# Narrow attention: where the Pool engine waits for the prepared batch while staging V pairs

A Trainium2 kernel in raw Bass, reviewed for correctness before it was run.

## The reference

~~~python
import numpy as np
import jax
import jax.numpy as jnp
def _softmax(x, axis=-1):
    return jax.nn.softmax(x, axis=axis)
def _gelu(x):
    return jax.nn.gelu(x, approximate=True)
def _silu(x):
    return jax.nn.silu(x)
def _sigmoid(x):
    return jax.nn.sigmoid(x)
def _layernorm(x, axis=-1, eps=1e-05):
    m = jnp.mean(x, axis=axis, keepdims=True)
    v = jnp.var(x, axis=axis, keepdims=True)
    return (x - m) / jnp.sqrt(v + eps)
def _scatter_add(tgt, idx, src, axis=0):
    return tgt.at[idx].add(src)
def _segment_sum(src, seg, n):
    return jax.ops.segment_sum(src, seg, n)
kernel_name = 'mk_flamingo_gated_d2_seqx_r8_6dcc77'
def setup_inputs(seed: int=0):
    np.random.seed(seed)
    _w = jnp.asarray
    def _rec_inputs():
        import jax
        import jax.numpy as jnp
        _rk = jax.random.key(seed)
        x = -0.000125 + 0.9999 * jax.random.normal(jax.random.fold_in(_rk, 1), (8, 256, 128), jnp.float32)
        _lenS = 256 - jax.random.randint(jax.random.fold_in(_rk, 7), (8,), 0, max(1, 256 // 4) + 1, jnp.int32)
        _lenS2 = 1601 - jax.random.randint(jax.random.fold_in(_rk, 8), (8,), 0, max(1, 1601 // 4) + 1, jnp.int32)
        _ctx_768P = jax.random.normal(jax.random.fold_in(_rk, 11), (8, 16, 96), jnp.float32)
        _ctx_768c = jax.random.dirichlet(jax.random.fold_in(_rk, 511), 0.3 * jnp.ones((16,), jnp.float32), (8, 1601))
        _ctx_768t = jnp.einsum('bsk,bkd->bsd', _ctx_768c, _ctx_768P)
        _ctx_768t = _ctx_768t * jax.lax.rsqrt(jnp.mean(jnp.square(_ctx_768t)) + 1e-12) * 0.953939
        ctx_768 = 0.00272024 + 0.999456 * (_ctx_768t + 0.3 * jax.random.normal(jax.random.fold_in(_rk, 611), (8, 1601, 96), jnp.float32))
        _g = jax.random.normal(jax.random.fold_in(_rk, 9001), (2, 2), jnp.float32)
        _g = jnp.sign(_g) * jnp.maximum(jnp.abs(_g), 1.0) + (_g == 0) * 1.0
        g_xattn = _g[0]
        g_ffn = _g[1]
        return (x, ctx_768, g_xattn, g_ffn)
    x, ctx_768, g_xattn, g_ffn = _rec_inputs()
    def _L0_xattn_setup():
        import jax, jax.numpy as jnp
        import numpy as np
        B, N, M = (8, 512, 77)
        Q_DIM, CTX_DIM = (128, 96)
        H, D = (16, 64)
        INNER = H * D
        key = jax.random.key(seed)
        ks = jax.random.split(key, 7)
        x = jax.random.normal(ks[0], (B, N, Q_DIM), dtype=jnp.float32)
        context = jax.random.normal(ks[1], (B, M, CTX_DIM), dtype=jnp.float32)
        Wq = jax.random.normal(ks[2], (Q_DIM, INNER), dtype=jnp.float32) * Q_DIM ** (-0.5)
        Wk = jax.random.normal(ks[3], (CTX_DIM, INNER), dtype=jnp.float32) * CTX_DIM ** (-0.5)
        Wv = jax.random.normal(ks[4], (CTX_DIM, INNER), dtype=jnp.float32) * CTX_DIM ** (-0.5)
        Wo = jax.random.normal(ks[5], (INNER, Q_DIM), dtype=jnp.float32) * INNER ** (-0.5)
        bo = jax.random.normal(ks[6], (Q_DIM,), dtype=jnp.float32) * 0.01
        return {'x': x, 'context': context, 'Wq': Wq, 'Wk': Wk, 'Wv': Wv, 'Wo': Wo, 'bo': bo}
    _L0_xattn_all = _L0_xattn_setup()
    _L0_xattn_in = {k: v for k, v in _L0_xattn_all.items() if k in ('Wq', 'Wk', 'Wv', 'Wo', 'bo')}
    del _L0_xattn_all
    def _L0_ffn_setup():
        import jax, jax.numpy as jnp
        import numpy as np
        NQ, NK, H, DH = (128, 64, 8, 64)
        key = jax.random.key(seed)
        ks = jax.random.split(key, 8)
        b, n, d, g = (4, 512, 128, 4)
        di = H * DH
        s = lambda fan: 1.0 / np.sqrt(fan)
        return {'x': jax.random.normal(ks[0], (b, n, d), jnp.float32), 'w_qr': jax.random.normal(ks[1], (g, d), jnp.float32) * s(d), 'w_kvr': jax.random.normal(ks[2], (g, d), jnp.float32) * s(d), 'w_q': jax.random.normal(ks[3], (g, di, d), jnp.float32) * s(d), 'w_kv': jax.random.normal(ks[4], (g, 2 * di, d), jnp.float32) * s(d), 'w_out': jax.random.normal(ks[5], (g, d, di), jnp.float32) * s(di), 'null_kv': jax.random.normal(ks[6], (2, g, H, 1, DH), jnp.float32), 'null_token': jax.random.normal(ks[7], (1, 1, d), jnp.float32)}
    _L0_ffn_all = _L0_ffn_setup()
    _L0_ffn_in = {k: v for k, v in _L0_ffn_all.items() if k in ('w_qr', 'w_kvr', 'w_q', 'w_kv', 'w_out', 'null_kv', 'null_token')}
    del _L0_ffn_all
    def _L1_xattn_setup():
        import jax, jax.numpy as jnp
        import numpy as np
        N_HEADS = 16
        key = jax.random.key(seed)
        ks = jax.random.split(key, 8)
        b, l, m = (8, 128, 128)
        d_embed, d_cross = (128, 96)
        s_q = 1.0 / np.sqrt(d_embed)
        s_kv = 1.0 / np.sqrt(d_cross)
        return {'x': jax.random.normal(ks[0], (b, l, d_embed), jnp.float32), 'y': jax.random.normal(ks[1], (b, m, d_cross), jnp.float32), 'Wq': jax.random.normal(ks[2], (d_embed, d_embed), jnp.float32) * s_q, 'bq': jax.random.normal(ks[3], (d_embed,), jnp.float32) * 0.01, 'Wkv': jax.random.normal(ks[4], (2 * d_embed, d_cross), jnp.float32) * s_kv, 'bkv': jax.random.normal(ks[5], (2 * d_embed,), jnp.float32) * 0.01, 'Wo': jax.random.normal(ks[6], (d_embed, d_embed), jnp.float32) * s_q, 'bo': jax.random.normal(ks[7], (d_embed,), jnp.float32) * 0.01}
    _L1_xattn_all = _L1_xattn_setup()
    _L1_xattn_in = {k: v for k, v in _L1_xattn_all.items() if k in ('Wq', 'bq', 'Wkv', 'bkv', 'Wo', 'bo')}
    del _L1_xattn_all
    def _L1_ffn_setup():
        import jax, jax.numpy as jnp
        import numpy as np
        D = 128
        E = 12
        HS = 2 * D
        HR = 3 * D
        TAU = 1.5
        def _geglu(h):
            a, g = jnp.split(h, 2, axis=-1)
            return a * jax.nn.gelu(g, approximate=False)
        key = jax.random.key(seed)
        ks = jax.random.split(key, 12)
        def xavier(k, shape):
            fan_in, fan_out = (shape[-2], shape[-1])
            lim = jnp.sqrt(6.0 / (fan_in + fan_out))
            return jax.random.uniform(k, shape, jnp.float32, -lim, lim)
        x = jax.random.normal(ks[0], (2, 128, D), jnp.float32)
        Ws1 = xavier(ks[1], (D, 2 * HS))
        bs1 = jnp.zeros((2 * HS,), jnp.float32)
        Ws2 = xavier(ks[2], (HS, D))
        bs2 = jnp.zeros((D,), jnp.float32)
        We1 = xavier(ks[3], (E, D, 2 * HR))
        be1 = jnp.zeros((E, 2 * HR), jnp.float32)
        We2 = xavier(ks[4], (E, HR, D))
        be2 = jnp.zeros((E, D), jnp.float32)
        Wr = xavier(ks[5], (D, E))
        br = jnp.zeros((E,), jnp.float32)
        return {'x': x, 'Ws1': Ws1, 'bs1': bs1, 'Ws2': Ws2, 'bs2': bs2, 'We1': We1, 'be1': be1, 'We2': We2, 'be2': be2, 'Wr': Wr, 'br': br}
    _L1_ffn_all = _L1_ffn_setup()
    _L1_ffn_in = {k: v for k, v in _L1_ffn_all.items() if k in ('Ws1', 'bs1', 'Ws2', 'bs2', 'We1', 'be1', 'We2', 'be2', 'Wr', 'br')}
    del _L1_ffn_all
    return {'x': x, 'ctx_768': ctx_768, 'g_xattn': g_xattn, 'g_ffn': g_ffn, 'L0_xattn_Wq': _L0_xattn_in['Wq'], 'L0_xattn_Wk': _L0_xattn_in['Wk'], 'L0_xattn_Wv': _L0_xattn_in['Wv'], 'L0_xattn_Wo': _L0_xattn_in['Wo'], 'L0_xattn_bo': _L0_xattn_in['bo'], 'L0_ffn_w_qr': _L0_ffn_in['w_qr'], 'L0_ffn_w_kvr': _L0_ffn_in['w_kvr'], 'L0_ffn_w_q': _L0_ffn_in['w_q'], 'L0_ffn_w_kv': _L0_ffn_in['w_kv'], 'L0_ffn_w_out': _L0_ffn_in['w_out'], 'L0_ffn_null_kv': _L0_ffn_in['null_kv'], 'L0_ffn_null_token': _L0_ffn_in['null_token'], 'L1_xattn_Wq': _L1_xattn_in['Wq'], 'L1_xattn_bq': _L1_xattn_in['bq'], 'L1_xattn_Wkv': _L1_xattn_in['Wkv'], 'L1_xattn_bkv': _L1_xattn_in['bkv'], 'L1_xattn_Wo': _L1_xattn_in['Wo'], 'L1_xattn_bo': _L1_xattn_in['bo'], 'L1_ffn_Ws1': _L1_ffn_in['Ws1'], 'L1_ffn_bs1': _L1_ffn_in['bs1'], 'L1_ffn_Ws2': _L1_ffn_in['Ws2'], 'L1_ffn_bs2': _L1_ffn_in['bs2'], 'L1_ffn_We1': _L1_ffn_in['We1'], 'L1_ffn_be1': _L1_ffn_in['be1'], 'L1_ffn_We2': _L1_ffn_in['We2'], 'L1_ffn_be2': _L1_ffn_in['be2'], 'L1_ffn_Wr': _L1_ffn_in['Wr'], 'L1_ffn_br': _L1_ffn_in['br']}
def reference(x, ctx_768, g_xattn, g_ffn, L0_xattn_Wq, L0_xattn_Wk, L0_xattn_Wv, L0_xattn_Wo, L0_xattn_bo, L0_ffn_w_qr, L0_ffn_w_kvr, L0_ffn_w_q, L0_ffn_w_kv, L0_ffn_w_out, L0_ffn_null_kv, L0_ffn_null_token, L1_xattn_Wq, L1_xattn_bq, L1_xattn_Wkv, L1_xattn_bkv, L1_xattn_Wo, L1_xattn_bo, L1_ffn_Ws1, L1_ffn_bs1, L1_ffn_Ws2, L1_ffn_bs2, L1_ffn_We1, L1_ffn_be1, L1_ffn_We2, L1_ffn_be2, L1_ffn_Wr, L1_ffn_br):
    import jax
    import jax.numpy as jnp
    def _L0_xattn_ref(x, context, Wq, Wk, Wv, Wo, bo):
        import jax, jax.numpy as jnp
        import numpy as np
        B, N, M = (8, 512, 77)
        Q_DIM, CTX_DIM = (128, 96)
        H, D = (16, 64)
        INNER = H * D
        scale = D ** (-0.5)
        def heads(t):
            b, s, _ = t.shape
            return t.reshape(b, s, H, D).transpose(0, 2, 1, 3)
        q = heads(x @ Wq)
        k = heads(context @ Wk)
        v = heads(context @ Wv)
        scores = jnp.einsum('bhid,bhjd->bhij', q, k) * scale
        attn = jax.nn.softmax(scores, axis=-1)
        out = jnp.einsum('bhij,bhjd->bhid', attn, v)
        out = out.transpose(0, 2, 1, 3).reshape(x.shape[0], x.shape[1], INNER)
        return out @ Wo + bo
    def _L0_ffn_ref(x, w_qr, w_kvr, w_q, w_kv, w_out, null_kv, null_token):
        import jax, jax.numpy as jnp
        import numpy as np
        NQ, NK, H, DH = (128, 64, 8, 64)
        b, n, d = x.shape
        g = w_qr.shape[0]
        bidx = jnp.arange(b)[:, None, None]
        q_logits = jnp.einsum('bnd,gd->bgn', x, w_qr)
        q_top, q_idx = jax.lax.top_k(q_logits, NQ)
        q_scores = jax.nn.sigmoid(q_top)[..., None]
        queries = x[bidx, q_idx]
        kv_logits = jnp.einsum('bnd,gd->bgn', x, w_kvr)
        kv_top, kv_idx = jax.lax.top_k(kv_logits, NK)
        kv_scores = jax.nn.sigmoid(kv_top)[:, :, None, :, None]
        key_values = x[bidx, kv_idx]
        q = jnp.einsum('bgnd,ged->bgne', queries, w_q)
        kv = jnp.einsum('bgnd,ged->bgne', key_values, w_kv)
        k, v = jnp.split(kv, 2, axis=-1)
        heads = lambda t: t.reshape(b, g, -1, H, DH).transpose(0, 1, 3, 2, 4)
        q, k, v = (heads(q), heads(k), heads(v))
        v = v * kv_scores
        nk = jnp.broadcast_to(null_kv[0][None], (b, g, H, 1, DH))
        nv = jnp.broadcast_to(null_kv[1][None], (b, g, H, 1, DH))
        k = jnp.concatenate([nk, k], axis=-2)
        v = jnp.concatenate([nv, v], axis=-2)
        attn = jax.nn.softmax(jnp.einsum('bghid,bghjd->bghij', q, k) * DH ** (-0.5), axis=-1)
        o = jnp.einsum('bghij,bghjd->bghid', attn, v)
        o = o.transpose(0, 1, 3, 2, 4).reshape(b, g, NQ, H * DH)
        o = jnp.einsum('bgne,gde->bgnd', o, w_out)
        o = o * q_scores
        flat_idx = q_idx.reshape(b, g * NQ)
        flat_o = o.reshape(b, g * NQ, d)
        b2 = jnp.arange(b)[:, None]
        summed = jnp.zeros_like(x).at[b2, flat_idx].add(flat_o)
        counts = jnp.zeros((b, n), x.dtype).at[b2, flat_idx].add(1.0)[..., None]
        meaned = summed / jnp.clip(counts, 1e-05)
        return jnp.where(counts > 0, meaned, null_token)
    def _L1_xattn_ref(x, y, Wq, bq, Wkv, bkv, Wo, bo):
        import jax, jax.numpy as jnp
        import numpy as np
        N_HEADS = 16
        b, l, d = x.shape
        m = y.shape[1]
        h = N_HEADS
        dh = d // h
        q = (jnp.einsum('bld,ed->ble', x, Wq) + bq).reshape(b, l, h, dh)
        kv = (jnp.einsum('bmc,ec->bme', y, Wkv) + bkv).reshape(b, m, h, 2 * dh)
        k, v = (kv[..., :dh], kv[..., dh:])
        scale = 1.0 / jnp.sqrt(jnp.asarray(dh, x.dtype))
        att = jax.nn.softmax(jnp.einsum('blhd,bmhd->blmh', q, k) * scale, axis=2)
        out = jnp.einsum('blmh,bmhd->blhd', att, v).reshape(b, l, d)
        return jnp.einsum('bld,ed->ble', out, Wo) + bo
    def _L1_ffn_ref(x, Ws1, bs1, Ws2, bs2, We1, be1, We2, be2, Wr, br):
        import jax, jax.numpy as jnp
        import numpy as np
        D = 128
        E = 12
        HS = 2 * D
        HR = 3 * D
        TAU = 1.5
        def _geglu(h):
            a, g = jnp.split(h, 2, axis=-1)
            return a * jax.nn.gelu(g, approximate=False)
        B, T, Dm = x.shape
        xf = x.reshape(-1, Dm)
        ys = _geglu(xf @ Ws1 + bs1) @ Ws2 + bs2
        logits = (xf @ Wr + br) / TAU
        top_val, top_idx = jax.lax.top_k(logits, 2)
        top_w = jax.nn.softmax(top_val, axis=-1)
        onehot = jax.nn.one_hot(top_idx, E, dtype=x.dtype)
        w = jnp.einsum('nke,nk->ne', onehot, top_w)
        h = jnp.einsum('nd,edh->enh', xf, We1) + be1[:, None, :]
        act = _geglu(h)
        yE = jnp.einsum('enh,ehd->end', act, We2) + be2[:, None, :]
        yr = jnp.einsum('end,ne->nd', yE, w)
        return (ys + yr).reshape(B, T, Dm)
    x = x + jnp.tanh(g_xattn[0]) * _L0_xattn_ref(_layernorm(x, axis=-1), ctx_768, L0_xattn_Wq, L0_xattn_Wk, L0_xattn_Wv, L0_xattn_Wo, L0_xattn_bo)
    x = x + jnp.tanh(g_ffn[0]) * _L0_ffn_ref(_layernorm(x, axis=-1), L0_ffn_w_qr, L0_ffn_w_kvr, L0_ffn_w_q, L0_ffn_w_kv, L0_ffn_w_out, L0_ffn_null_kv, L0_ffn_null_token)
    x = x + jnp.tanh(g_xattn[1]) * _L1_xattn_ref(_layernorm(x, axis=-1), ctx_768, L1_xattn_Wq, L1_xattn_bq, L1_xattn_Wkv, L1_xattn_bkv, L1_xattn_Wo, L1_xattn_bo)
    x = x + jnp.tanh(g_ffn[1]) * _L1_ffn_ref(_layernorm(x, axis=-1), L1_ffn_Ws1, L1_ffn_bs1, L1_ffn_Ws2, L1_ffn_bs2, L1_ffn_We1, L1_ffn_be1, L1_ffn_We2, L1_ffn_be2, L1_ffn_Wr, L1_ffn_br)
    return x
_drawn_inputs = setup_inputs
def setup_inputs(seed=0):
    import zlib
    import numpy as np
    out = dict(_drawn_inputs(seed))
    spreads = {'g_ffn': (-1.0, 0.6),
     'L1_ffn_bs1': (0.0, 0.1),
     'L1_ffn_bs2': (0.0, 0.1),
     'L1_ffn_be1': (0.0, 0.296),
     'L1_ffn_be2': (0.0, 0.1),
     'L1_ffn_br': (0.0, 0.282)}
    factors = {'L0_xattn_bo': 3.7,
     'L0_ffn_null_kv': 4.596,
     'L1_xattn_bq': 25.601,
     'L1_xattn_bkv': 4.556,
     'L1_xattn_bo': 4.507}
    for name, (base, spread) in spreads.items():
        noise = np.random.default_rng([zlib.crc32(name.encode()), seed]).standard_normal(out[name].shape)
        drawn = base * np.exp(spread * noise) if base else spread * noise
        out[name] = jnp.asarray(drawn.astype(out[name].dtype))
    for name, factor in factors.items():
        out[name] = (out[name] * factor).astype(out[name].dtype)
    return out
~~~

## The kernel before

This version passed the check below.

Parts that the change does not touch are left out, as marked.

~~~python
from contextlib import ExitStack
import concourse.bass as bass
from concourse import mybir
P = 128
F32 = mybir.dt.float32
F16 = mybir.dt.float16
ALU = mybir.AluOpType
ACT = mybir.ActivationFunctionType
AX_X = mybir.AxisListType.X
NB, S, D = 8, 256, 128
NT = NB * S // P
TB = S // P
C, T = 96, 1601
C1 = C + 1
H = 16
NP = H // 2
KT = (T + P - 1) // P
KLAST = T - (KT - 1) * P
E0 = 64
EPS = 1e-5
SPLIT = 64.0
UNSPLIT = 1.0 / (SPLIT * SPLIT)
CHUNK = [(0, 401), (401, 400), (801, 400), (1201, 400)]
NC = len(CHUNK)
UNITS = H * TB
# ... lines 26 to 34 left out
class Pool_:
    def __init__(self, nc, ctx, tag):
        self.nc, self.ctx, self.tag = nc, ctx, tag
    def sb(self, name, shape, dt=F32):
        return self.ctx.enter_context(self.nc.sbuf_tensor(f"{self.tag}_{name}", shape, dt))
    def ps(self, name, shape, dt=F32):
        return self.ctx.enter_context(self.nc.psum_tensor(f"{self.tag}_{name}", shape, dt))
    def sem(self, name):
        return self.ctx.enter_context(self.nc.semaphore(f"{self.tag}_{name}"))
# ... lines 44 to 94 left out
def wide_setup(nc, A, wide_M, wide_VO, gate):
    HB = 4
# ... lines 97 to 135 left out
RING = 3
PRING = 4
PAIR = 2 * S
# ... lines 139 to 159 left out
def wide_attention(nc, A, x, xnT, wide_M, wide_VO, bias, ident):
    MAXIMA = 2 * TB * NC
    FIRST = NP + NP * MAXIMA + 1
    BATCH = NP + NP * MAXIMA + 1 + TB * NP
# ... lines 164 to 441 left out
G, NQ, NK, HR, E = 4, 128, 64, 8, 64
KK = NK + 1
CH = HR * E // P
def routed_attention(nc, A, x, xn, xnT, null, gate, ident):
    with ExitStack() as ctx:
# ... lines 447 to 473 left out
        V = m.sb("V", [KK, 2, HR * E])
# ... lines 475 to 480 left out
        PT = m.sb("PT", [KK, 2, CH, S])
# ... lines 482 to 531 left out
        with nc.Block() as block:
# ... lines 533 to 713 left out
            def _(dve):
                FIRST_STEPS = 13
                BATCH_STEPS = G * (2 * TB + FIRST_STEPS + 4) + 4 + 2 * TB
# ... lines 717 to 741 left out
                    dve.wait_ge(exk_done, s + 1)
                    c.step(dve.tensor_scalar(exk[:, par:par + 1], exk[:, par:par + 1], 1.0, None, ALU.add))
                    dve.reciprocal(kvs[:, par:par + 1], exk[:, par:par + 1]).then_inc(kvs_done, 1)
                def null_key(b, g, par):
                    s = b * G + g
                    dve.wait_ge(k_kept, s + 1)
                    dve.wait_ge(v_kept, s + 1)
                    dve.tensor_copy(V[NK:KK, par, :], nv[NK:KK, g, :])
                    dve.tensor_copy(kT[:, par, :, NK:KK], nk[:, g, :, None]).then_inc(null_in, 1)
                def first():
                    c = Chain(dve, own)
                    dve.wait_ge(const, 3)
                    dve.wait_ge(w_in, 16 * 7)
                    route(c, 0, 0, 0)
                    weigh(c, 0, 0, 0)
                    null_key(0, 0, 0)
                    assert c.n == FIRST_STEPS, c.n
                def step(b, g, has_next):
                    s = b * G + g
                    par = g % 2
                    nb, ng = following(b, g)
                    if g == 0:
                        step.chain = Chain(dve, own, FIRST_STEPS + BATCH_STEPS * b)
                    c = step.chain
                    for i in range(TB):
                        dve.wait_ge(s_full, TB * s + i + 1)
                        v = pS[:, :, 0:CH * KK].rearrange("p e (c k) -> p e c k", c=CH)
                        c.step(dve.tensor_reduce(m8[:, i], v, AX_X, ALU.max))
                        dve.tensor_tensor(Pr[:, i], v, m8[:, i, :, :, None].to_broadcast([P, 2, CH, KK]),
                                          ALU.subtract).then_inc(s_kept, 1)
                    if has_next:
                        route(c, nb, ng, 1 - par)
                    for i in range(TB):
                        dve.wait_ge(e_done, TB * s + i + 1)
                        c.step(dve.tensor_reduce(m8[:, i], Pr[:, i], AX_X, ALU.add))
                        dve.reciprocal(r8[:, i], m8[:, i]).then_inc(r_done, 1)
                    if has_next:
                        weigh(c, nb, ng, 1 - par)
                    c.step(dve.tensor_scalar(exq[:, par, :], exq[:, par, :], 1.0, None, ALU.add))
                    c.step(dve.reciprocal(exq[:, par, :], exq[:, par, :]))
                    c.step(dve.tensor_tensor(qs[:, par, :], exq[:, par, :], mask[:, par, :], ALU.mult))
                    if g == 0:
                        c.step(dve.tensor_copy(cnt[:, :], mask[:, par, :]))
                    else:
                        c.step(dve.tensor_tensor(cnt[:, :], cnt[:, :], mask[:, par, :], ALU.add))
                    for i in range(TB):
                        dve.wait_ge(t_odd, TB * s + i + 1)
                        dve.tensor_copy(PT[:, 1, :, i * P:(i + 1) * P],
                                        pA[0:KK, :].rearrange("p (c q) -> p c q", c=CH)).then_inc(odd_kept, 1)
                    if has_next:
                        null_key(nb, ng, 1 - par)
                    dve.wait_ge(y_full, s + 1)
                    dve.wait_ge(y_kept, TB * s)
                    for i in range(TB):
                        y = pV[:, i * P:(i + 1) * P]
                        if g == 0:
                            dve.tensor_scalar(summed[:, i, :], y, qs[:, par, i:i + 1], None,
                                              ALU.mult).then_inc(y_kept, 1)
                        else:
                            dve.scalar_tensor_tensor(summed[:, i, :], y, qs[:, par, i:i + 1], summed[:, i, :],
                                                     ALU.mult, ALU.add).then_inc(y_kept, 1)
                    if g == G - 1:
                        c.step(dve.tensor_scalar(inv[:, :], cnt[:, :], 1e-5, None, ALU.max))
                        c.step(dve.reciprocal(inv[:, :], inv[:, :]))
                        c.step(dve.tensor_scalar(inv[:, :], inv[:, :], gate, None, ALU.mult))
                        c.step(dve.tensor_scalar(none[:, :], cnt[:, :], 0.0, None, ALU.is_equal))
                        dve.wait_ge(y_kept, TB * (s + 1))
                        for i in range(TB):
                            xt = x[:, TB * b + i, :]
                            c.step(dve.scalar_tensor_tensor(xt, summed[:, i, :], inv[:, i:i + 1], xt,
                                                            ALU.mult, ALU.add))
                            c.step(dve.scalar_tensor_tensor(xt, null, none[:, i:i + 1], xt, ALU.mult, ALU.add))
                        if has_next:
                            assert c.n == BATCH_STEPS, c.n
                steps(dve, step, first)
def routed_layouts(n, a):
    import numpy as np
    wkv = n["L0_ffn_w_kv"].reshape(G, 2, HR * E, D)
    router = np.stack([n["L0_ffn_w_qr"], n["L0_ffn_w_kvr"]], 1)
    a["r_router"] = np.broadcast_to(router.transpose(2, 0, 1)[:, :, :, None], (D, G, 2, P))
    a["r_wq"] = n["L0_ffn_w_q"].transpose(2, 0, 1)
    a["r_wk"] = wkv[:, 0].transpose(2, 0, 1)
    a["r_wv"] = wkv[:, 1].transpose(2, 0, 1)
    a["r_wo"] = n["L0_ffn_w_out"].reshape(G, D, CH, P).transpose(3, 0, 2, 1)
    nkv = n["L0_ffn_null_kv"].reshape(2, G, HR * E)
    a["r_null_k"] = nkv[0].reshape(G, CH, P).transpose(2, 0, 1)
    a["r_null_v"] = nkv[1][None]
DH = D // H
GH = 4
NG = H // GH
QD = P // GH
VD = DH + 1
def narrow_attention(nc, A, x, xnT, bias, gate, ident):
    MAXIMA = 2 * TB * NC
    VT = 3
    NV = (KT + VT - 1) // VT
    PREP = NG + NG * NC + NV
    FIRST = PREP + NP * MAXIMA + 1
    BATCH = PREP + NP * MAXIMA + 1 + TB * NP + 2
    PER_SLOT = 3
    QSLOTS = (PREP + PER_SLOT - 1) // PER_SLOT
    with ExitStack() as ctx:
        m = Pool_(nc, ctx, "na")
        wq = m.sb("wq", [D, NG, P])
        bq = m.sb("bq", [P, NG])
        wk = m.sb("wk", [C1, NG, P])
        wv = m.sb("wv", [C1, H * VD])
        wo = m.sb("wo", [D, D])
        lows = m.sb("lows", [P, 2])
        fold = m.sb("fold", [P, 2 * VD])
        ctxT = m.sb("ctxT", [C1, T])
        k16 = m.sb("k16", [P, 2, NG, T], F16)
        kh = m.sb("kh", [P, 2, CHUNK[0][1]], F16)
        q16 = m.sb("q16", [P, 2, H * S], F16)
        qa = m.sb("qa", [P, S])
        q_h = m.sb("q_h", [P, S], F16)
        vall = m.sb("vall", [P, 2, KT, H * VD])
        vst = m.sb("vst", [P, 2, KT, 2, QD])
        prob = m.sb("prob", [P, PRING + 1, PAIR])
        acc = m.sb("acc", [P, 2, S])
        mx = m.sb("mx", [P, UNITS * NC])
        mu = m.sb("mu", [P, UNITS])
        shift = m.sb("shift", [UNITS, P], F16)
        att = m.sb("att", [P, TB, H, VD])
        rec = m.sb("rec", [P, TB, H])
        attn = m.sb("attn", [P, TB, D])
        attnT = m.sb("attnT", [D, TB * P])
        scores = m.ps("scores", [P, RING + 1, PAIR])
        helper = m.ps("helper", [P, 2, 512])
        pacc = m.ps("pacc", [P, 2, 512])
        w_in = m.sem("w_in")
        w_ready = m.sem("w_ready")
        ctxT_in = m.sem("ctxT_in")
        v_clear = m.sem("v_clear")
        v_staged = m.sem("v_staged")
        kh_ready = m.sem("kh_ready")
        q_step = m.sem("q_step")
        filled = m.sem("helper_filled")
        freed = m.sem("helper_freed")
        prepared = m.sem("prepared")
        mu_ready = m.sem("mu_ready")
        shift_in = m.sem("shift_in")
        scores_ready = m.sem("scores_ready")
        exp_done = m.sem("exp_done")
        pv_done = m.sem("pv_done")
        acc_ready = m.sem("acc_ready")
        out_step = m.sem("out_step")
        attn_ready = m.sem("attn_ready")
        def prep_items(kind, t):
            if kind != "first":
                return range(0)
            return range(PER_SLOT * t, min(PER_SLOT * (t + 1), PREP))
        def maxima(kind, t):
            if kind == "first":
                return range(4 * (t - QSLOTS), 4 * (t - QSLOTS + 1)) if QSLOTS <= t < QSLOTS + 4 else range(0)
            if kind == "idle":
                return range(0)
            return range(2 * t, 2 * t + 2) if t < 8 else range(0)
        assert QSLOTS + 4 <= KT
        def start_fill(b, p, kind, par):
            if isinstance(p, int) and p == 0:
                return FIRST + BATCH * b, (FIRST + BATCH * par) % 2
            if kind == "idle":
                return FIRST + BATCH * b + TB * (p - 1), (FIRST + BATCH * par) % 2
            return (FIRST + BATCH * b + PREP + MAXIMA + (MAXIMA + TB) * (p - 1),
                    (FIRST + BATCH * par + PREP + MAXIMA) % 2)
        def is_p(p, v):
            return isinstance(p, int) and p == v
        with nc.Block() as block:
            @block.sync
            def _(sp):
                for sb_, name in ((wq, "n_wq"), (bq, "n_bq"), (wk, "n_wk"), (wv, "n_wv"), (wo, "n_wo"),
                                  (lows, "n_lows"), (fold, "n_fold")):
                    sp.dma_start(sb_[:], A[name]).then_inc(w_in, 16)
                def load_T(b):
                    if b >= 1:
                        sp.wait_ge(filled, PREP if b == 1 else FIRST + BATCH * (b - 2) + PREP)
                    sp.dma_start(ctxT[:, :], A["ctxT"][b]).then_inc(ctxT_in, 16)
                def put_shift(b):
                    n = FIRST if b == 0 else FIRST + BATCH * b - TB - 2
                    sp.wait_ge(freed, n)
                    for i in range(GH):
                        row = QD * i + 3 * DH
                        for g in range(NG):
                            h, u = GH * g + i, 2 * (NG * i + g)
                            sp.dma_start(q16[row:row + 1, b % 2, h * S:(h + 1) * S].rearrange("a (q n) -> a q n", q=TB),
                                         shift[u:u + TB, :]).then_inc(shift_in, 16)
                load_T(0)
                load_T(1)
                put_shift(0)
                for b in range(1, NB):
                    if b + 1 < NB:
                        load_T(b + 1)
                    put_shift(b)
            @block.gpsimd
            def _(pool):
                pool.memset(vall[:, :, KT - 1, :], 0.0).then_inc(v_clear, 1)
                pool.memset(vst[:, :, :, :, :], 0.0).then_inc(v_clear, 1)
                pool.wait_ge(v_clear, 2)
                def batch(b, buf, prepares):
                    pool.wait_ge(prepared, b + 1)
                    with pool.Fori(0, NP // 2) as i:
                        for par in range(2):
                            p = 2 * i + par
                            pool.wait_ge(pv_done, KT * (b * NP + p))
                            for j in range(2):
                                pool.tensor_copy(vst[:, par, :, j, 0:VD],
                                                 vall[:, buf, :, bass.ds((2 * p + j) * VD, VD)]).then_inc(v_staged, 1)
                over_batches(pool, batch)
            @block.tensor
            def _(pe):
                def fill(f):
                    if not (isinstance(f, int) and f < 2):
                        pe.wait_ge(freed, f - 1)
                def prepare(nb, j, f, bank):
                    fill(f)
                    if j < NG:
                        ins = pe.matmul(helper[:, bank, 0:S], wq[:, j, :], xnT[:, bass.ds(nb * S, S)],
                                        start=True, stop=True)
                    elif j < NG + NG * NC:
                        g, c = divmod(j - NG, NC)
                        c0, w = CHUNK[c]
                        if j == NG:
                            pe.wait_ge(ctxT_in, 16 * nb + 16)
                        ins = pe.matmul(helper[:, bank, 0:w], wk[:, g, :], ctxT[:, c0:c0 + w], start=True, stop=True)
                    else:
                        t0 = VT * (j - NG - NG * NC)
                        for i, t in enumerate(range(t0, min(t0 + VT, KT))):
                            ins = pe.matmul(helper[0:keys(t), bank, i * H * VD:(i + 1) * H * VD],
                                            ctxT[:, t * P:t * P + keys(t)], wv[:, :], start=True, stop=True)
                    ins.then_inc(filled, 1)
                def maximum(buf, p, g, k, f, bank):
                    c0, w = CHUNK[k % NC]
                    fill(f)
                    pe.matmul(helper[:, bank, 0:w], q16[:, buf, bass.ds((4 * p + k // NC) * P, P)],
                              k16[:, buf, g, c0:c0 + w], start=True, stop=True).then_inc(filled, 1)
                def turn_mu(nb, f, bank):
                    pe.wait_ge(mu_ready, nb + 1)
                    fill(f)
                    pe.transpose(helper[0:UNITS, bank, 0:P], mu[:, :], ident[:, :]).then_inc(filled, 1)
                def score(b, p, g, buf, t):
                    n = (b * NP + p) * KT + t
                    if t == 0 and is_p(p, 0):
                        pe.wait_ge(shift_in, 16 * H * (b + 1))
                    pe.wait_ge(exp_done, KT + n - since_last(t, RING) + 1)
                    pe.matmul(scores[0:keys(t), score_slot(t), :], k16[:, buf, g, t * P:t * P + keys(t)],
                              q16[:, buf, bass.ds(p * PAIR, PAIR)], start=True, stop=True).then_inc(scores_ready, 1)
                def attend(p, par, t):
                    for j in range(2):
                        r = QD * (2 * (t % 2) + j)
                        ins = pe.matmul(pacc[r:r + QD, par, 0:S], vst[0:keys(t), par, t, j, :],
                                        prob[0:keys(t), prob_slot(t), j * S:(j + 1) * S],
                                        start=(t < 2), stop=(t >= KT - 2))
                    ins.then_inc(pv_done, 1)
                def project(b, p, par, f, bank):
                    pe.wait_ge(acc_ready, b * NP + p + 3)
                    for i in range(TB):
                        fill(f + i)
                        pe.matmul(helper[:, (bank + i) % 2, 0:2 * VD], acc[:, par, i * P:(i + 1) * P], fold[:, :],
                                  start=True, stop=True).then_inc(filled, 1)
                def output(b, f, bank):
                    pe.wait_ge(attn_ready, b + 1)
                    fill(f)
                    for i in range(TB):
                        ins = pe.transpose(helper[:, bank, i * P:(i + 1) * P], attn[:, i, :], ident[:, :])
                    ins.then_inc(filled, 1)
                    pe.wait_ge(freed, f + 1)
                    for i in range(TB):
                        ins = pe.matmul(helper[:, (bank + 1) % 2, i * P:(i + 1) * P], attnT[:, i * P:(i + 1) * P],
                                        wo[:, :], start=True, stop=True)
                    ins.then_inc(filled, 1)
                def batch(b, buf, prepares):
                    def pair(p, par, kind, g):
                        f, bank = start_fill(b, p, kind, buf)
                        n = (b * NP + p) * KT
                        k = 0
                        gn = g + 1 if par == 1 and not is_p(p, NP - 1) else g
                        for t in range(KT):
                            if t + 2 < KT:
                                score(b, p, g, buf, t + 2)
                            elif kind == "last":
                                score(b + 1, 0, 0, 1 - buf, t + 2 - KT)
                            elif not is_p(p, NP - 1):
                                score(b, p + 1, gn, buf, t + 2 - KT)
                            for i in prep_items(kind, t):
                                prepare(b + 1, i, f + k, (bank + k) % 2)
                                k += 1
                            for i in maxima(kind, t):
                                maximum(1 - buf, p, g, i, f + k, (bank + k) % 2)
                                k += 1
                            if t == 2 and not is_p(p, 0):
                                project(b, p - 1, 1 - par, f + k, (bank + k) % 2)
                                k += TB
                            if kind == "last" and t == 9:
                                turn_mu(b + 1, f + k, (bank + k) % 2)
                                k += 1
                            if t == 1:
                                pe.wait_ge(acc_ready, b * NP + p + 1)
                                pe.wait_ge(v_staged, 2 * (b * NP + p + 1))
                            if t % 2 == 1 or t == KT - 1:
                                pe.wait_ge(exp_done, KT + n + t + 1)
                                if t % 2 == 1:
                                    attend(p, par, t - 1)
                                attend(p, par, t)
                        if is_p(p, NP - 1):
                            project(b, p, par, f + k, (bank + k) % 2)
                            k += TB
                            output(b, f + k, (bank + k) % 2)
                    over_pairs(pe, pair, prepares)
                pe.wait_ge(w_ready, 4)
                for j in range(PREP):
                    prepare(0, j, j, j % 2)
                pe.wait_ge(prepared, 1)
                for p in range(NP):
                    for k in range(MAXIMA):
                        maximum(0, p, p // 2, k, PREP + MAXIMA * p + k, (PREP + k) % 2)
                turn_mu(0, FIRST - 1, (FIRST - 1) % 2)
                for t in range(2):
                    score(0, 0, 0, 0, t)
                over_batches(pe, batch)
            @block.scalar
            def _(act):
                act.sem_inc(exp_done, KT)
                act.sem_inc(acc_ready, 2)
                def keep_k_hi(nb, j, f, bank):
                    w = CHUNK[(j - NG) % NC][1]
                    act.wait_ge(filled, f + 1)
                    act.activation(kh[:, bank, 0:w], helper[:, bank, 0:w], ACT.Copy).then_inc(kh_ready, 1)
                def keep_acc(b, p, par):
                    act.wait_ge(pv_done, KT * (b * NP + p + 2))
                    act.activation(acc[:, par, :], pacc[:, par, 0:S], ACT.Copy).then_inc(acc_ready, 1)
                def batch(b, buf, prepares):
                    def pair(p, par, kind, _):
                        f, bank = start_fill(b, p, kind, buf)
                        n = (b * NP + p) * KT
                        for t in range(KT):
                            act.wait_ge(scores_ready, n + t + 1)
                            act.wait_ge(pv_done, KT + n + t - since_last(t, PRING) + 1)
                            act.activation(prob[0:keys(t), prob_slot(t), :],
                                           scores[0:keys(t), score_slot(t), :], ACT.Exp,
                                           scale=UNSPLIT).then_inc(exp_done, 1)
                            if t == 0 and not is_p(p, 0):
                                keep_acc(b, p - 1, 1 - par)
                            for i in prep_items(kind, t):
                                if NG <= i < NG + NG * NC:
                                    keep_k_hi(b + 1, i, f + i, (bank + i) % 2)
                        if is_p(p, NP - 1):
                            keep_acc(b, p, par)
                    over_pairs(act, pair, prepares)
                for j in range(NG, NG + NG * NC):
                    keep_k_hi(0, j, j, j % 2)
                over_batches(act, batch)
            @block.vector
            def _(dve):
                dve.sem_inc(pv_done, KT)
                dve.memset(q16[:, :, :], 0.0).then_inc(q_step, 1)
                dve.tensor_tensor(x[:, :, :], x[:, :, :], bias[:, None, :].to_broadcast([P, NT, D]),
                                  ALU.add).then_inc(q_step, 1)
                dve.wait_ge(w_in, 16 * 7)
                dve.tensor_scalar(wk[:, :, :], wk[:, :, :], SPLIT, None, ALU.mult).then_inc(w_ready, 1)
                dve.tensor_scalar(wq[:, :, :], wq[:, :, :], SPLIT * DH ** -0.5, None, ALU.mult).then_inc(w_ready, 1)
                dve.tensor_scalar(bq[:, :], bq[:, :], SPLIT * DH ** -0.5, None, ALU.mult).then_inc(w_ready, 1)
                dve.tensor_scalar(wo[:, :], wo[:, :], gate, None, ALU.mult).then_inc(w_ready, 1)
                dve.wait_ge(w_ready, 4)
                dve.wait_ge(q_step, 2)
                dve.wait_ge(v_clear, 2)
                def prepare(nb, buf, j, f, bank):
                    dve.wait_ge(filled, f + 1)
                    if j < NG:
                        s = 2 + (2 + GH) * (NG * nb + j)
                        dve.wait_ge(q_step, s)
                        dve.tensor_scalar(qa[:, :], helper[:, bank, 0:S], bq[:, j:j + 1], None,
                                          ALU.add).then_inc(q_step, 1)
                        dve.wait_ge(q_step, s + 1)
                        dve.tensor_copy(q_h[:, :], qa[:, :]).then_inc(q_step, 1)
                        dve.wait_ge(q_step, s + 2)
                        for i in range(GH):
                            r = slice(QD * i, QD * (i + 1))
                            h = GH * j + i
                            dve.scalar_tensor_tensor(q16[r, buf, h * S:(h + 1) * S], q_h[r, :], lows[r, 1:2],
                                                     qa[r, :], ALU.mult, ALU.add).then_inc(q_step, 1)
                        dve.wait_ge(q_step, s + 2 + GH)
                        dve.sem_inc(freed, 1)
                    elif j < NG + NG * NC:
                        g, c = divmod(j - NG, NC)
                        c0, w = CHUNK[c]
                        dve.wait_ge(kh_ready, NG * NC * nb + j - NG + 1)
                        dve.scalar_tensor_tensor(k16[:, buf, g, c0:c0 + w], kh[:, bank, 0:w], lows[:, 0:1],
                                                 helper[:, bank, 0:w], ALU.mult, ALU.add).then_inc(freed, 1)
                    else:
                        t0 = VT * (j - NG - NG * NC)
                        n = min(VT, KT - t0)
                        k = keys(t0 + n - 1)
                        assert n == 1 or k == P
                        dve.tensor_copy(vall[0:k, buf, t0:t0 + n, :].rearrange("p t v -> p (t v)"),
                                        helper[0:k, bank, 0:n * H * VD]).then_inc(freed, 1)
                        if j == PREP - 1:
                            dve.wait_ge(freed, f + 1)
                            dve.sem_inc(prepared, 1)
                def maximum(p, k, f, bank):
                    w = CHUNK[k % NC][1]
                    dve.wait_ge(filled, f + 1)
                    dve.tensor_reduce(mx[:, bass.ds(MAXIMA * p + k, 1)], helper[:, bank, 0:w], AX_X,
                                      ALU.max).then_inc(freed, 1)
                def gather_mu(nb, f):
# ... lines 1147 to 1244 left out
NE, HRT, HSH, TAU = 12, 384, 256, 1.5
RC, SC = HRT // P, HSH // P
BLK = 512
NBLK = NB * S // BLK
BT = BLK // P
def experts(nc, A, x, xnT, bias, gate, ident):
    CHUNKS = SC + NE * RC
    with ExitStack() as ctx:
# ... lines 1253 to 1263 left out
        L = m.sb("logits", [P, NT, NE])
# ... lines 1265 to 1445 left out
def expert_layouts(n, a):
# ... lines 1447 to 1455 left out
    a["e_br"] = np.tile(n["L1_ffn_br"].reshape(1, NE), (P, 1))
# ... lines 1457 to 1487 left out
def store(nc, x, out):
    with nc.semaphore("stored") as stored, nc.Block() as block:
# ... lines 1490 to 1494 left out
ROWVECS = [G_XATTN0, G_FFN0, G_XATTN1, G_FFN1]
# ... lines 1496 to 1523 left out
def laid_out(i):
    import numpy as np
    f = np.float32
    B, T_, C_ = i["ctx_768"].shape
# ... lines 1528 to 1530 left out
    tile = lambda v: np.tile(np.asarray(v).reshape(1, -1), (P, 1))
# ... lines 1532 to 1548 left out
def kernel(**inputs):
# ... lines 1550 to 1554 left out
    A = {k: nc.dram_tensor(k, v.shape, F32, kind="ExternalInput").ap() for k, v in arrays.items()}
    out = nc.dram_tensor("out", (P, NT, D), F32, kind="ExternalOutput").ap()
# ... lines 1557 to 1561 left out
~~~

## The change

The Pool engine copies each head pair's V slices, with their extra column, from the double-buffered `vall` into the zero-padded staging tile `vst`, so that TensorE can use them as a wide stationary operand. It may read `vall` for batch `b` only once VectorE has signalled `prepared` for that batch. The wait on `prepared` now stands beside the wait on `pv_done` in the body of the pair loop. Each staging step thus names both of its preconditions: V of the batch is present, and the `vst` half is free again.

~~~diff
--- before.py
+++ after.py
@@ -938,12 +938,12 @@
                 pool.memset(vall[:, :, KT - 1, :], 0.0).then_inc(v_clear, 1)
                 pool.memset(vst[:, :, :, :, :], 0.0).then_inc(v_clear, 1)
                 pool.wait_ge(v_clear, 2)
                 def batch(b, buf, prepares):
-                    pool.wait_ge(prepared, b + 1)
                     with pool.Fori(0, NP // 2) as i:
                         for par in range(2):
                             p = 2 * i + par
+                            pool.wait_ge(prepared, b + 1)
                             pool.wait_ge(pv_done, KT * (b * NP + p))
                             for j in range(2):
                                 pool.tensor_copy(vst[:, par, :, j, 0:VD],
                                                  vall[:, buf, :, bass.ds((2 * p + j) * VD, VD)]).then_inc(v_staged, 1)
~~~

## The check

The check is the build for the chip, then a run in the instruction-level simulator with its race detector on. The run must end, and the outputs must be finite and agree with the reference within bounds. The ways it can end:

A. it passes
B. a data race: two accesses to the same memory (SBUF, PSUM or DRAM) that nothing orders, a PSUM bank conflict among them
C. a semaphore race: a wait that different increments can meet, or an increment or clear that is not ordered with a wait and can change what the wait sees
D. deadlock or hang: instructions wait on each other for ever, whether the build finds the cycle, the simulator stops, or the run times out
E. NaN or inf turns up in an output or on the way
F. wrong values: finite, but they differ from the reference by more than the check allows
G. a read of memory that was never written or still holds another tile's data, or an access out of bounds
H. the build refuses the kernel: no space, an operand or instruction that the hardware rules do not allow, or a check of the builder such as low-precision accumulation
I. the chip stops the program with an error

## The review, before the run

The change moves one line, `pool.wait_ge(prepared, b + 1)`, from before the Pool loop into its body. Per batch it now runs 8 times (4 trips, two values of `par`) instead of once, so 64 times in all.

**First read of `vall` in a batch (RAW).** VectorE writes `vall[0:k, buf, ...]`. At `j == PREP - 1` it runs `dve.wait_ge(freed, f + 1)` and then `dve.sem_inc(prepared, 1)`. In the new code the first trip, `par = 0`, still waits for `b + 1` before any `tensor_copy`. Later trips wait for it again, so no read loses its ordering.

**Deadlock.** `prepared` only rises within the block. It gets one increment for batch 0 and one for each next batch prepared during the "first" pair, so it reaches `NB` = 8. The largest wait is `7 + 1` = 8. Once the first trip has passed, the other seven waits are already true. The Pool can therefore block on `prepared` only where it could before.

**A wait that overlaps a later increment.** This place deserves the least trust.
- PREP = 4 + 16 + 5 = 25 and `PER_SLOT` is 3, so item 24 falls at t = 8 of pair 0.
- Before that, at t = 1, TensorE waits for `v_staged` of pair 0. In the old code the increment to `b + 2` therefore always came after the only wait of batch `b`.
- In the new code the wait of pair 1 may run while VectorE raises `prepared` from `b + 1` to `b + 2`. Pairs 3 to 7 usually find `b + 2`.
- The wait is "at least", and only VectorE increments `prepared`, in its own order. The increment that reaches `b + 1` is thus always the same one.
- The version that passed already overlaps waits this way. The Pool stages one pair ahead through the `KT` head start on `pv_done`, so `v_staged` can pass the value TensorE waits for. `filled` and `freed` do the same over two helper banks. The detector accepted those.

**`vall` reused (WAR).** Batch `b + 1` is prepared into `1 - buf`, last read by the Pool for pair 7 of batch `b - 1`. TensorE waits for `v_staged` ≥ 2·8·b = 16b in that pair, before it issues the fills for `b + 1`. VectorE writes only after `filled`. The moved line takes no part in this chain.

**`vst` reused.** `pool.wait_ge(pv_done, KT * (b * NP + p))` is unchanged. With the 13 granted at the start, it means pair p − 2, the last user of the same `par`, is finished. Both copies still increment `v_staged`, and TensorE still waits for `2 * (b * NP + p + 1)`.

**Initial zeros.** `pool.wait_ge(v_clear, 2)` still stands ahead of all batches. The padding of `vst` and the last key tile of `vall` are written as before.

**Build.** If `b` is a loop value, `b + 1` is now computed inside the inner loop. `KT * (b * NP + p)` in the same body already used `b` there, so `b` is live anyway. Register need grows by a temporary at most; TensorE's stream evaluates many more such expressions. Two waits in a row before an instruction are common in this file, as with `acc_ready` and `v_staged` on TensorE.

**Last batch and block end.** The last batch prepares nothing further, and its waits ask for 8, already reached. The extra waits come before the Pool's last copies, so they finish inside the block.

**Numerics, shapes, PSUM.** No operand, slice or arithmetic changes. The Pool touches SBUF only. The cost is 56 extra waits that are already met.

Chances: A 95%, B 1%, C 2%, D 0.5%, E 0.2%, F 0.4%, G 0.2%, H 0.6%, I 0.1%.

Forecast: A

## The result

The version passed the check.

## An earlier try

An earlier version of this change read memory that it had not written, or went out of bounds:

~~~text
RuntimeError: Attempt to read data for sbuf tensor na_vall (id: 98) accessed memory that's potentially conflicting with
  - wa_q_hi (line 39, 
~~~

From that version to this one:

~~~diff
--- before.py
+++ after.py
@@ -936,18 +936,19 @@
             @block.gpsimd
             def _(pool):
                 pool.memset(vall[:, :, KT - 1, :], 0.0).then_inc(v_clear, 1)
                 pool.memset(vst[:, :, :, :, :], 0.0).then_inc(v_clear, 1)
                 pool.wait_ge(v_clear, 2)
                 def batch(b, buf, prepares):
                     with pool.Fori(0, NP // 2) as i:
                         for par in range(2):
                             p = 2 * i + par
+                            pool.wait_ge(prepared, b + 1)
                             pool.wait_ge(pv_done, KT * (b * NP + p))
                             for j in range(2):
                                 pool.tensor_copy(vst[:, par, :, j, 0:VD],
                                                  vall[:, buf, :, bass.ds((2 * p + j) * VD, VD)]).then_inc(v_staged, 1)
                 over_batches(pool, batch)
             @block.tensor
             def _(pe):
                 def fill(f):
                     if not (isinstance(f, int) and f < 2):
~~~

## Which parts matter

Each of these was run through the same check:

- the change without its part at lines 942 to 942 (from `pool.wait_ge(prepared, b + 1)`) of the kernel before: passed the check
- the change without its part at lines 946 to 946 (from `pool.wait_ge(pv_done, KT * (b * NP + p))`) of the kernel before: read memory that it had not written, or went out of bounds ("RuntimeError: Attempt to read data for sbuf tensor na_vall (id: 98) accessed memory that's potentially conflicting with /   - wa_q_hi (line 39, ")

## Why

**What decides it.** The runs separate the presence of the wait from its place. With `pool.wait_ge(prepared, b + 1)` in the pair loop, the kernel passes. With that line both before the loop and inside it, the kernel passes too. With it in neither place, the run stops on "Attempt to read data for sbuf tensor na_vall", because those bytes still conflict with `wa_q_hi`. The earlier try is that same version, without any wait on `prepared`.

**Why the other wait cannot stand in for it.** `pool.wait_ge(pv_done, KT * (b * NP + p))` protects `vst`, not `vall`. In batch 0, pair 0 asks for 0, which is true at once. Pair 1 asks for KT = 13, which `dve.sem_inc(pv_done, KT)` grants at the start. Neither value says anything about V.

The Pool's only other guard is `pool.wait_ge(v_clear, 2)`. It covers the memset of `vall[:, :, KT - 1, :]`, one key tile of 13, and the memset of `vst`. The staging copy reads all 13 tiles.

VectorE also waits for `v_clear` before it prepares anything. It then handles 4 Q items and 16 K items, and first writes `vall` at item 20 of the 25. Without `prepared`, nothing holds the Pool back until then, so its first copy meets bytes that `wa_q_hi` still owns. The message as printed does not name the trip; that it is the first is inferred from the count above.

**Why the new place is enough.** The wait comes before the `tensor_copy` lines in the same instruction stream. The first trip with `par = 0` therefore cannot read `vall` until VectorE has run `dve.wait_ge(freed, f + 1)` and `dve.sem_inc(prepared, 1)` after item 24. The remaining seven waits of a batch ask for a value already reached.

**Waits that overlap the next increment.** Item 24 falls at t = 8 of pair 0, so a later wait may run while `prepared` moves from `b + 1` to `b + 2`. The test is "at least" and the printed increments come from VectorE alone, so the same increment always satisfies it. The race detector accepted this in both passing runs that have the wait in the loop.

**Deadlock.** In the Pool's code, both `v_clear` increments come before the first wait on `prepared`. VectorE waits for `v_clear` first and raises `prepared` later. The Pool waits for VectorE there, and VectorE's earlier wait on the Pool is already met, so there is no cycle at that wait.

**Reuse of `vall`.** TensorE's `pe.wait_ge(v_staged, 2 * (b * NP + p + 1))` in pair 7 of batch b − 1 asks for 16b. It precedes the fills for batch b + 1, whose V items VectorE copies into the same half. The moved line plays no part in this.

**What is not settled.** For batches after the first, `pv_done` may already imply the wait. Pair 0 of a batch needs 8b − 1 finished pairs, and TensorE's fills in pair 0 of batch b − 1 wait for `freed`. A version that waits only for batch 0 was not run. `over_batches` and the tail of VectorE's code are left out, so the total of 8 increments is inferred from the printed protocol and the fact that the run ended.

## On a chip

The Trainium skill's "Trainium Architecture — The Big Picture" says that engines run in parallel and synchronise only through semaphores, so the `prepared` wait is needed on a chip as well, at least in batch 0. The order rests on semaphores in the code, not on timing, but no run on a chip is shown.

## The review in hindsight

The forecast was right. The deciding step was the check of the first read of `vall`: "the first trip, `par = 0`, still waits for `b + 1` before any `tensor_copy`". The two runs without any wait on `prepared`, both of the same code, confirm that this order is needed.

There is one gap. The doubt about the overlapping semaphore increment was fair, but the review never worked out what `pv_done` alone would allow. The values 0 and 13 for the first two pairs of batch 0, against the head start of 13, show from the code that `prepared` is the only guard on the fresh V in those pairs. That number would have pointed at the place where a slip does break the kernel, as a read of bytes owned by `wa_q_hi`.

## What to carry to other kernels

When a wait is moved, ask which data it alone protects, and put the first-trip values into every other wait in the loop. On the trips that its head start covers, a semaphore that guards reuse of a buffer says nothing about whether the source has been written. Moving a "at least" wait on a counter that only rises from before a loop into its body kept the order here, while dropping it made the first reader meet an earlier tensor's bytes.
